# A change to a kernel

A Trainium2 kernel in raw Bass. Each change is traced through the code before it is run; then its result is given, and at the end why.

## The inputs

The reference program's inputs, by name, type and shape:

~~~text
L0_attn_x: float32 [8, 512, 128]
L0_attn_W_in: float32 [128, 1056]
L0_attn_A_log: float32 [32]
L0_attn_dt_bias: float32 [32]
L0_attn_B_norm_bias: float32 [1, 64]
L0_attn_C_norm_bias: float32 [1, 64]
L0_attn_W_out: float32 [256, 128]
L0_ffn_W_r: float32 [128, 128]
L0_ffn_W_k: float32 [128, 128]
L0_ffn_W_v: float32 [128, 128]
L0_ffn_mu_r: float32 [128]
L0_ffn_mu_k: float32 [128]
~~~

## The kernel

This version passes the check below. Parts that the changes do not touch are left out, as marked.

~~~python
from contextlib import ExitStack
import numpy as np
import concourse.bass as bass
from concourse import mybir
F32 = mybir.dt.float32
F32R = mybir.dt.float32r
I32 = mybir.dt.int32
ALU = mybir.AluOpType
ACT = mybir.ActivationFunctionType
AX_X = mybir.AxisListType.X
B, T, D = 8, 512, 128
L = 64
NC_ = T // L
NQ = B // 2
NT = NC_ * NQ
H, P, R, N = 32, 8, 2, 64
DI = H * P
G3 = R + 1
O_BC, O_Z, O_X, O_S = 0, G3 * N, G3 * N + DI, G3 * N + DI + DI * R
NS = 3 * H
WCOLS = O_S + NS
AK = 8
MAX_A = 68.0 / (0.5 * L / 2)
EPS_LN, EPS_RMS = 1e-5, 1e-6
SCALE2_INV = float(N * R)
MAGIC = 1.5 * 2.0 ** 23
TWO_PI_HI = 6.28125
TWO_PI_LO = float(2 * np.pi - 6.28125)
PI_IN = 3.1415925
MOM = 6
FAC_STEPS = 3
FFN_STEPS = NT + 4 * NQ
FLAG_AT = 6
S_A, S_LN, S_CUM, F_AT = 1, 3, (5, 7), 10
CS_FIRST, CS_HALF, TABLES_AT = 15, 19, 23
TURN_STEPS = 6
SPLIT_AT = 20
FIRST_MOM = 5
CONSTS = ["ident", "centring", "shift", "edge", "masks", "tri", "ones", "centre", "other", "late", "early", "hot"]
# ... lines 40 to 59 left out
def build(nc, x, w_in, a_log, dt_bias, bc_bias, w_out, w_r, w_k, w_v, mu, consts, out, force_general=False):
    ctx = ExitStack()
    with ctx:
        def sb(name, *shape, dt=F32):
            return ctx.enter_context(nc.sbuf_tensor(name, list(shape), dt))
        def sem(name):
            return ctx.enter_context(nc.semaphore(name))
        def at(buf, i):
            if isinstance(i, int):
                return buf[:, i, :]
            return buf[:, bass.ds(i, 1), :].rearrange("p a n -> p (a n)")
        def wait_past(eng, semaphore, value):
            if not isinstance(value, int) or value > 0:
                eng.wait_ge(semaphore, value)
        def steps(eng, n, body, first=1):
            for k in range(first):
                body(k)
            with eng.Fori(first, n) as k:
                body(k)
# ... lines 79 to 109 left out
        halfn = sb("halfn", 128, 8)
        rs_all = sb("rs_all", 128, NT)
        eps_all = sb("eps_all", 128, NT)
        w_s = sb("w_s", 128, NS)
        rsn = sb("rsn", 128, 2)
        one = sb("one", 128, 1)
        def ps(n):
            return ctx.enter_context(nc.psum_tensor(f"bank{n}", [128, 512], F32))
        bank = [ps(n) for n in range(3)]
        pair = ctx.enter_context(nc.psum_tensor("pair", [128, R, 512], F32))
        bank += [pair[:, r, :] for r in range(R)] + [ps(n) for n in range(5, 8)]
        zbc_ps, x_ps = bank[0], bank[1]
        t_ps, inter_ps = bank[2][:, 0:DI], bank[2][:, DI:]
        yt_ps, scores = bank[3][:, 0:DI], pair[:, :, DI:DI + L]
        p_ps, o_ps, fk_ps = bank[5][:, 0:DI], bank[5][:, DI:DI + D], bank[5][:, DI + D:DI + D + H]
        y_ps, ffn_ps = bank[6][:, 0:DI], bank[7]
        def ffn_bank(name, c):
            return bank[{"t": 7, "k": 0, "r": 1, "v": 2}[name]] if c >= NC_ - 2 else ffn_ps
        def c_(name):
            return cm[:, CONSTS.index(name), :]
        s_x = [sem(f"x_loaded{c}") for c in range(NC_)]
# ... lines 131 to 138 left out
        a_st, a_mo, a_rs, a_tr, a_ev, a_mm, a_scaled, a_tanh, a_dt, a_exp = (sem(n) for n in (
            "a_stats", "a_moments", "a_rstd", "a_transposed", "a_evacuated", "a_projected", "a_scaled", "a_tanh",
            "a_dt", "a_exp"))
        s_eps = sem("eps_scaled")
        s_ws, s_wc, s_whi = sem("w_scalars_centred"), sem("w_in_centred"), sem("w_high")
        TURN_BANKS, SCALAR_BANKS, W_BANKS = (0, 1, 4, 5), (2, 3, 7), (6, 0)
        CUM_BANKS, DECAY_BANKS, ANGLE_BANKS, NEXT_BANKS = (6, 7), (2, 3), (4, 5), (6, 7)
        s2 = sem("tables_scalar")
        t_min, t_sig, t_clip, t_la, t_mdt, t_th, t_pre = (sem("table_" + n) for n in (
            "min", "sigmoid", "dt", "log_decay", "mean_dt", "theta", "prefix"))
        t_g, t_b = ([sem(f"table_{n}{j}") for j in range(2)] for n in ("g", "b"))
        t_turn = [sem(f"table_turns{j}") for j in range(2)]
        p_cum, p_decay, p_ang, p_next = (sem("sums_" + n) for n in ("decay", "to_next", "angles", "next_b"))
# ... lines 152 to 154 left out
        def scratch(n):
            return o_all[:].rearrange("p t d -> p (t d)")[:, n * NT * H:(n + 1) * NT * H]\
                .rearrange("p (t h) -> p t h", h=H)
# ... lines 158 to 161 left out
        def within(n):
            return not isinstance(n, int) or 0 <= n < NT
        def of_tile(buf, n):
            return buf[:, n:n + 1] if isinstance(n, int) else buf[:, bass.ds(n, 1)]
        def w2_of(n):
            if isinstance(n, int):
                return w2_all[:, n].rearrange("p a h -> p (a h)")
            return w2_all[:, bass.ds(n, 1)].rearrange("p t a h -> p (t a h)")
        def half(h):
            return slice(64 * h, 64 * h + 64)
        def carries(i):
            return not isinstance(i, int) or i < NT - NQ
        def flat(buf):
            return buf[:].rearrange("p t h -> p (t h)")
# ... lines 176 to 193 left out
        x1 = sb("x1", 128, 2, DI * R)
# ... lines 195 to 197 left out
        st = sb("st", 128, NQ, DI)
# ... lines 199 to 209 left out
        S = {n: sem(n) for n in names}
        G = {n: sem("g_" + n) for n in ("oh x1k fk_ps fk_sb s1 y_ps yk p_ps st zero own".split())}
        fst = sb("fst", 128, 2 * NQ, 6)
        fmo = sb("fmo", 128, 6, 2 * NQ)
        frs = sb("frs", 128, 2 * NQ)
        fnb = sb("fnb", 128, 2 * NQ)
# ... lines 216 to 221 left out
        kr = sb("kr", 128, B * L)
        ka = sb("ka", 128, B * L)
        th = sb("th", 128, NQ, D)
        wv_half = sb("wv_half", 128, D)
        ff = sb("ff", 128, NQ, D)
        f2 = sb("f2", 128, NQ, D)
        cnames = ("x1 stats mom pow norm_bias mom3 pow3 norm_bias3 normed tr_ps tr_sb carried shifted k_ps k_relu k_act r_ps th "
                  "v_ps f stats3 res outv").split()
        C = {n: sem("c_" + n) for n in cnames}
        s_mix = sem("mixing_weights")
        s_wo = sem("w_out_centred")
        stored = sem("stored")
        fac_v, fac_p = sem("factors_vector"), sem("factors_pool")
        def valid(c):
            return 0 <= c < NC_
        def tiles_in(c):
            return slice(c * NQ, c * NQ + NQ)
        def moments(dve, stats, mo, n, chain, base, eps):
            n = n if isinstance(n, slice) else slice(0, n)
            even, odd = stats[:, n, 1], stats[:, n, 4]
            nc.vector.tensor_tensor(mo[:, 0, n], even, odd, ALU.add).then_inc(chain, 1)
            nc.vector.tensor_tensor(mo[:, 1, n], even, odd, ALU.subtract).then_inc(chain, 1)
            nc.vector.tensor_tensor(mo[:, 2, n], stats[:, n, 2], stats[:, n, 5], ALU.add).then_inc(chain, 1)
            dve.wait_ge(chain, base + 2)
            nc.vector.tensor_tensor(mo[:, 3, n], mo[:, 1, n], mo[:, 1, n], ALU.mult).then_inc(chain, 1)
            dve.wait_ge(chain, base + 4)
            nc.vector.scalar_tensor_tensor(out=mo[:, 4, n], in0=mo[:, 3, n], scalar=float(D // 4),
                                           in1=mo[:, 2, n], op0=ALU.mult, op1=ALU.add).then_inc(chain, 1)
            dve.wait_ge(chain, base + 5)
            nc.vector.tensor_scalar(mo[:, 5, n], mo[:, 4, n], 1.0 / D, float(eps), ALU.mult, ALU.add).then_inc(chain, 1)
# ... lines 252 to 272 left out
        def _(pool):
# ... lines 274 to 286 left out
            def lower_part(n, par):
                pool.wait_ge(S["x_hi"], n + 1)
                if not isinstance(n, int) or n >= 2:
                    pool.wait_ge(S["x_ps"], n - 1)
                    pool.wait_ge(S["zbc_ps"], n - 1)
                nc.gpsimd.tensor_tensor(x_lo[:, par], at(xnT_all, n), x_hi[:, par].bitcast(F32),
                                        ALU.subtract).then_inc(S["x_lo"], 1)
# ... lines 294 to 308 left out
            def early(n, par):
                pool.wait_ge(S["sq_done"], n + 1)
                if isinstance(n, int) and n == 0:
                    pool.wait_ge(s_eps, 1)
                nc.gpsimd.tensor_tensor(mse[:], msb[:, par], of_tile(eps_all, n).broadcast_to([128, R]), ALU.add)\
                    .then_inc(S["mse_ready"], 1)
                pool.wait_ge(S["mse_ready"], n + 1)
                nc.gpsimd.tensor_tensor(rb[:, par], mse[:], halfn[:, 0:R], ALU.pow).then_inc(S["rb_ready"], 1)
# ... lines 317 to 326 left out
            def decayed_z(n, q):
                pool.wait_ge(S["z_silu"], n + 1)
                nc.gpsimd.tensor_tensor(zs[:, q].rearrange("p (h e) -> p h e", e=P),
                                        zs[:, q].rearrange("p (h e) -> p h e", e=P),
                                        at(ec_all, n).unsqueeze(2).broadcast_to([128, H, P]),
                                        ALU.mult).then_inc(S["zec_ready"], 1)
            def state(i, q):
                pool.wait_ge(S["p_added"], i + 1)
                pool.wait_ge(S["inter_ps"], i + 1)
                nc.gpsimd.tensor_tensor(st[:, q].rearrange("p (h e) -> p h e", e=P),
                                        sp[:].rearrange("p (h e) -> p h e", e=P),
                                        at(f_all, i).unsqueeze(2).broadcast_to([128, H, P]),
                                        ALU.mult).then_inc(S["st_ready"], 1)
            def factors(c):
                pool.wait_ge(fac_v, FAC_STEPS * (c + 1))
                nc.gpsimd.tensor_tensor(tokc[:, 7, tiles_in(c)], tokc[:, 6, tiles_in(c)], halfn[:, 0:NQ],
                                        ALU.pow).then_inc(fac_p, 1)
            def rstd2(c):
                pool.wait_ge(C["mom"], MOM * (c + 1))
                wait_past(pool, C["norm_bias"], c)
                wait_past(pool, C["normed"], c * NQ)
                nc.gpsimd.tensor_tensor(frs[:, 0:NQ], fmo[:, 5, 0:NQ], halfn[:, 0:NQ], ALU.pow).then_inc(C["pow"], 1)
            def rstd3(c):
                pool.wait_ge(C["mom3"], MOM * (c + 1))
                wait_past(pool, C["norm_bias3"], c)
                wait_past(pool, C["res"], c * NQ)
                nc.gpsimd.tensor_tensor(frs[:, NQ:], fmo[:, 5, NQ:], halfn[:, 0:NQ], ALU.pow).then_inc(C["pow3"], 1)
            def carry(c):
                if c == 0:
                    pool.wait_ge(S["st_zero"], 2)
                else:
                    pool.wait_ge(C["r_ps"], c)
                    pool.wait_ge(C["tr_sb"], c)
                nc.gpsimd.tensor_tensor(prevT[:, :, 0:1], curT[:, :, L - 1:L],
                                        one[:].unsqueeze(1).broadcast_to([128, B, 1]), ALU.mult).then_inc(C["carried"], 1)
            def ffn(n):
                c, q = divmod(n, NQ)
                if q == 1 and valid(c - 2):
                    carry(c - 2)
                if q == 2 and valid(c - 1):
                    factors(c - 1)
                if q == 2 and valid(c - 3):
                    rstd3(c - 3)
                if q == 3 and valid(c - 1):
                    rstd2(c - 1)
            def gated(n, q, par):
                pool.wait_ge(S["ysum_ready"], n + 1)
                if not isinstance(n, int) or n >= 2:
                    pool.wait_ge(S["yt_ps"], n - 1)
                    pool.wait_ge(S["ysq_done"], n - 1)
                nc.gpsimd.tensor_tensor(y[:, par], ysum[:, par], zs[:, q], ALU.mult).then_inc(S["y_ready"], 1)
            def step(n, q, general):
                if within(n + 3) and not (isinstance(n, int) and n + 3 < 2):
                    lower_part(n + 3, (q + 3) % 2)
                if within(n + 2):
                    early(n + 2, q % 2)
                if within(n):
                    gated(n, q, q % 2)
                if within(n + 2):
                    token_factors(n + 2, q % 2)
                    decayed_z(n + 2, (q + 2) % NQ)
                if within(n) and not general and carries(n):
                    state(n, q)
                ffn(n)
            def tiles(general):
                for n in range(-2, NT):
                    if n == NQ:
                        pool.wait_ge(S["weights"], 4)
                    step(n, n % NQ, general)
            pool.wait_ge(prep, FLAG_AT)
# ... lines 397 to 405 left out
        def _(act):
# ... lines 407 to 416 left out
            def evacuate(n):
                act.wait_ge(a_tr, n + 1)
                nc.scalar.activation(xnT_all[:, 4 * n:4 * n + 4], bank[TURN_BANKS[n % 4]][:], ACT.Copy).then_inc(a_ev, 1)
            def tanh_lam(k):
                act.wait_ge(a_scaled, 2 * (k + 1))
                t = slice(k * AK, k * AK + AK)
                nc.scalar.activation(b_all[:, t], s_all[:, t, H:2 * H], ACT.Tanh, scale=0.5).then_inc(a_tanh, 1)
            def exp_dt(k):
                act.wait_ge(a_dt, k + 1)
                dt = dt_all[:, k * AK:k * AK + AK]
                nc.scalar.activation(dt, dt, ACT.Exp).then_inc(a_exp, 1)
# ... lines 428 to 481 left out
            def rstd_of(n, par):
                nc.scalar.activation(rsn[:, par:par + 1], of_tile(rs_all, n), ACT.Copy).then_inc(S["rs_now"], 1)
            def x_gate(n, par):
                act.wait_ge(S["rs_now"], n + 1)
                act.wait_ge(S["x_ps"], n + 1)
                nc.scalar.activation(x_ps[:], x_ps[:], ACT.Silu, scale=rsn[:, par:par + 1]).then_inc(S["x_silu"], 1)
# ... lines 488 to 493 left out
            def turned(n, par):
                act.wait_ge(S["t_ps"], n + 1)
                nc.scalar.activation(bt[:, par].rearrange("p g m -> p (g m)"), t_ps, ACT.Copy).then_inc(S["t_sb"], 1)
            def late_yt(i):
                act.wait_ge(S["yt_ps"], i + 1)
                act.wait_ge(S["o_ps"], i)
                nc.scalar.activation(yt[:].rearrange("p k m -> p (k m)"), yt_ps, ACT.Copy).then_inc(S["yt_sb"], 1)
            def late_ysq(i, par):
                act.wait_ge(S["ysq_done"], i)
# ... lines 503 to 505 left out
            def late_o(i):
                act.wait_ge(S["o_ps"], i + 1)
                nc.scalar.activation(at(o_all, i), o_ps, ACT.Copy)
                act.wait_ge(S["o_sb"], i)
                nc.scalar.activation(junk_o[:], o_ps, ACT.Square, scale=float(D) ** -0.5,
                                     accum_out=at(osq_all, i)).then_inc(S["o_sb"], 1)
            def state_part(n, par):
                act.wait_ge(S["inter_ps"], n + 1)
                if not isinstance(n, int) or n >= 2:
                    act.wait_ge(S["ysum_ready"], n - 1)
                nc.scalar.activation(zt[:, par], inter_ps, ACT.Copy).then_inc(S["zt_sb"], 1)
            def empty_ffn_bank(n):
                c, q = divmod(n, NQ)
                if q == 0 and valid(c - 3):
                    gate_r(c - 3)
                if q == 2 and valid(c - 2):
                    turned_x(c - 2)
                if q == 3 and valid(c - 2):
                    k_relu(c - 2)
            def step(n, q):
                if within(n - 2):
                    late_o(n - 2)
                if within(n + 1):
                    x_gate(n + 1, (q + 1) % 2)
                    turned(n + 1, (q + 1) % 2)
                if within(n + 3) and not (isinstance(n, int) and n + 3 < 2):
                    copy_in(n + 3, (q + 3) % 2)
                empty_ffn_bank(n)
                if within(n - 1):
                    late_yt(n - 1)
                if within(n):
                    state_part(n, q % 2)
                if within(n + 2):
                    squares(n + 2, q % 2)
                    rstd_of(n + 2, q % 2)
                    z_gate(n + 2, (q + 2) % NQ)
                if within(n - 1):
                    late_ysq(n - 1, (q + 1) % 2)
            def normed(c):
                act.wait_ge(C["norm_bias"], c + 1)
                wait_past(act, C["tr_ps"], c)
                for q in range(NQ):
                    nc.scalar.activation(xn2[:, q], x_all[:, c * NQ + q], ACT.Identity, scale=frs[:, q:q + 1],
                                         bias=fnb[:, q:q + 1]).then_inc(C["normed"], 1)
            def gate_r(c):
                act.wait_ge(C["r_ps"], c + 1)
                wait_past(act, C["f"], c * NQ)
                nc.scalar.activation(th[:].rearrange("p q d -> p (q d)"), ffn_bank("r", c)[:], ACT.Tanh,
                                     scale=0.5).then_inc(C["th"], 1)
            def turned_x(c):
                act.wait_ge(C["tr_ps"], c + 1)
                act.wait_ge(C["carried"], c + 1)
                wait_past(act, C["r_ps"], c)
                x_t = ffn_bank("t", c)[:].rearrange("p (b l) -> p b l", b=B)
                nc.scalar.activation(curT[:], x_t, ACT.Copy).then_inc(C["tr_sb"], 1)
                nc.scalar.activation(prevT[:, :, 1:], x_t[:, :, 0:L - 1], ACT.Copy).then_inc(C["shifted"], 1)
            def k_relu(c):
                act.wait_ge(C["k_ps"], c + 1)
                wait_past(act, C["k_act"], c)
                nc.scalar.activation(kr[:], ffn_bank("k", c)[:], ACT.Relu).then_inc(C["k_relu"], 1)
            def k_square(c):
                act.wait_ge(C["k_relu"], c + 1)
                wait_past(act, C["v_ps"], c)
                nc.scalar.activation(ka[:], kr[:], ACT.Square).then_inc(C["k_act"], 1)
            def outputs(c):
                act.wait_ge(C["norm_bias3"], c + 1)
                for q in range(NQ):
                    act.wait_ge(C["res"], c * NQ + q + 1)
                    nc.scalar.activation(o_all[:, c * NQ + q], f2[:, q], ACT.Identity,
                                         bias=fnb[:, NQ + q:NQ + q + 1]).then_inc(C["outv"], 1)
            def ffn(n):
                c, q = divmod(n, NQ)
                if q == 0 and valid(c - 2):
                    normed(c - 2)
                if q == 1 and valid(c - 4):
                    outputs(c - 4)
                if q == 3 and valid(c - 2):
                    k_square(c - 2)
            act.wait_ge(S["st_zero"], 2)
            for n in range(-2, FFN_STEPS):
                step(n, n % NQ)
                ffn(n)
                if n < 0:
                    cos_sin(0, slice(NQ, NT // 2), range(2 * n + 4, 2 * n + 6))
# ... lines 590 to 592 left out
        def _(pe):
# ... lines 594 to 610 left out
            def centre_w(j):
                pe.wait_ge(s_wp, 16)
                nc.tensor.matmul(bank[W_BANKS[j]][:, 0:480], c_("centring"), w_sb[:, 480 * j:480 * j + 480], start=True,
                                 stop=True).then_inc(s_wc, 1)
# ... lines 615 to 644 left out
            E = NQ * H
# ... lines 646 to 684 left out
                pe.wait_ge(S["t_sb"], n)
                pe.wait_ge(S["zt_sb"], max(n - 1, 0))
                for k in range(2):
                    mm = nc.tensor.transpose(t_ps[:, 128 * k:128 * k + 128],
                                             turned_bc[:, q, k:k + 2].rearrange("p g n -> p (g n)"), c_("ident"))
                mm.then_inc(S["t_ps"], 1)
            def score(n, par):
                pe.wait_ge(S["t_sb"], n + 1)
                pe.wait_ge(S["sg_ready"], n)
                wait_past(pe, S["yt_sb"], n - 1)
                for r in range(R):
                    for h in range(2):
                        mm = nc.tensor.matmul(scores[half(h), r], bt[half(r), par, r, half(h)],
                                              bt[half(r), par, 1 - r, half(h)], start=True, stop=True)
                mm.then_inc(S["sg_ps"], 1)
            def rx(buf, r):
                return buf.rearrange("p (h r e) -> p r h e", r=R, e=P)[:, r]
# ... lines 702 to 706 left out
            def from_state(to, par, state):
                for h in range(2):
                    mm = nc.tensor.matmul(to[half(h)], bt[half(1 - h), par, h, half(h)], state[half(1 - h)], start=True,
                                          stop=True)
                return mm
# ... lines 712 to 716 left out
            def mix(n, q, par):
                if n >= NQ:
                    pe.wait_ge(S["st_ready"], n - NQ + 1)
                else:
                    pe.wait_ge(S["st_zero"], 2)
                    pe.wait_ge(t_turn[1], 3)
                pe.wait_ge(S["t_sb"], min(n + 2, NT))
                from_state(inter_ps, par, st[:, q]).then_inc(S["inter_ps"], 1)
                pe.wait_ge(S["x1_ready"], n + 1)
                wait_past(pe, S["o_sb"], n - 1)
                pe.wait_ge(S["ysum_ready"], n)
                pe.wait_ge(S["sg_ready"], n + 1)
                pe.wait_ge(S["p_added"], min(n, NT - NQ))
                for r in range(R):
                    within_chunk(0, r, x1[:, par], start=(r == 0), stop=False)
                    if carries(n):
                        mm = new_state(r, q, x1[:, par])
                if carries(n):
                    mm.then_inc(S["p_ps"], 1)
                pe.wait_ge(S["xg_ready"], n + 1)
                for r in range(R):
                    mm = within_chunk(1, r, xg[:, par], start=False, stop=(r == R - 1))
                mm.then_inc(S["y_ps"], 1)
            def mix_general(i, q, par):
                def gate():
                    nc.tensor.matmul(scores[:, 1, 0:1], c_("ident"), one[:], start=True, stop=True)
                def token(t):
                    n = i * L + t
                    pe.wait_ge(G["oh"], n + 1)
                    wait_past(pe, G["fk_sb"], n)
                    wait_past(pe, G["st"], n)
                    nc.tensor.matmul(fk_ps, oh[:], s_all[:, i, 0:H], start=True, stop=True)\
                        .then_inc(G["fk_ps"], 1)
                    pe.wait_ge(G["s1"], n + 1)
                    wait_past(pe, G["yk"], n)
                    gate()
                    from_state(y_ps, par, sk[:]).then_inc(G["y_ps"], 1)
                    pe.wait_ge(G["x1k"], n + 1)
                    wait_past(pe, G["st"], n)
                    gate()
                    for r in range(R):
                        mm = new_state(r, q, xk[:])
                    mm.then_inc(G["p_ps"], 1)
                pe.wait_ge(S["sg_ready"], i + 1)
                pe.wait_ge(S["x1_ready"], i + 1)
                pe.wait_ge(S["xg_ready"], i + 1)
                pe.wait_ge(S["ysum_ready"], i)
                pe.wait_ge(S["t_sb"], min(i + 2, NT))
                wait_past(pe, G["st"], i * L)
                if i == 0:
                    pe.wait_ge(t_turn[1], 3)
                wait_past(pe, S["o_sb"], i - 1)
                from_state(inter_ps, par, st[:, q]).then_inc(S["inter_ps"], 1)
                steps(pe, L, token, first=1 if i == 0 else 0)
                pe.wait_ge(G["yk"], (i + 1) * L)
                for r in range(R):
                    mm = within_chunk(1, r, xg[:, par], start=(r == 0), stop=(r == R - 1))
                mm.then_inc(S["y_ps"], 1)
            def y_turn(i, par):
                pe.wait_ge(S["y_ready"], i + 1)
                pe.wait_ge(S["sg_ready"], min(i + 2, NT))
                for k in range(2):
                    mm = nc.tensor.transpose(yt_ps[:, k * 128:k * 128 + 128], y[:, par, k * 128:k * 128 + 128],
                                             c_("ident"))
                mm.then_inc(S["yt_ps"], 1)
            def y_out(i, general):
                pe.wait_ge(S["yt_sb"], i + 1)
                if general:
                    pe.wait_ge(G["st"], min(i + 2, NT) * L)
                else:
                    pe.wait_ge(S["p_added"], min(i + 2, NT - NQ))
                pe.wait_ge(S["o_sb"], i)
                if i == 0:
                    pe.wait_ge(s_wo, 4)
                for k in range(2):
                    mm = nc.tensor.matmul(o_ps, yt[:, k], wo_sb[:, k], start=(k == 0), stop=(k == 1))
                mm.then_inc(S["o_ps"], 1)
            cur = curT[:].rearrange("p b l -> p (b l)")
            prev = prevT[:].rearrange("p b l -> p (b l)")
            def turn_normed(c):
                pe.wait_ge(C["normed"], c * NQ + NQ)
                if c == 0:
                    pe.wait_ge(S["weights"], 4)
                else:
                    pe.wait_ge(C["f"], c * NQ)
                for q in range(NQ):
                    mm = nc.tensor.transpose(ffn_bank("t", c)[:, q * 128:q * 128 + 128], xn2[:, q], c_("ident"))
                mm.then_inc(C["tr_ps"], 1)
            def project_k(c):
                pe.wait_ge(C["tr_sb"], c + 1)
                pe.wait_ge(C["carried"], c + 1)
                pe.wait_ge(C["shifted"], c + 1)
                if c == 0:
                    pe.wait_ge(s_mix, 6)
                else:
                    pe.wait_ge(C["k_relu"], c)
                nc.tensor.matmul(ffn_bank("k", c)[:], w_cur[:, 0], cur, start=True, stop=False)
                nc.tensor.matmul(ffn_bank("k", c)[:], w_prev[:, 0], prev, start=False, stop=True).then_inc(C["k_ps"], 1)
            def project_r(c):
                r_ps = ffn_bank("r", c)
                wait_past(pe, C["th"], c)
                if r_ps is ffn_ps:
                    pe.wait_ge(C["k_relu"], c + 1)
                for q in range(NQ):
                    nc.tensor.matmul(r_ps[:, q * D:q * D + D], cur[:, q * 128:q * 128 + 128], w_cur[:, 1],
                                     start=True, stop=False)
                    mm = nc.tensor.matmul(r_ps[:, q * D:q * D + D], prev[:, q * 128:q * 128 + 128], w_prev[:, 1],
                                          start=False, stop=True)
                mm.then_inc(C["r_ps"], 1)
            def project_v(c):
                v_ps = ffn_bank("v", c)
                pe.wait_ge(C["k_act"], c + 1)
                if v_ps is ffn_ps:
                    pe.wait_ge(C["th"], c + 1)
                else:
                    pe.wait_ge(C["f"], c * NQ)
                for q in range(NQ):
                    mm = nc.tensor.matmul(v_ps[:, q * D:q * D + D], ka[:, q * 128:q * 128 + 128], wv_half[:],
                                          start=True, stop=True)
                mm.then_inc(C["v_ps"], 1)
            def ffn(n):
                c, q = divmod(n, NQ)
                if q == 0 and valid(c - 3):
                    project_v(c - 3)
                if q == 1 and valid(c - 2):
                    turn_normed(c - 2)
                if q == 2 and valid(c - 2):
                    project_k(c - 2)
                if q == 3 and valid(c - 2):
                    project_r(c - 2)
            def step(n, general):
                q, par, other = n % NQ, n % 2, (n + 1) % 2
                if 0 < n + 1 < NT:
                    project_x(n + 1, other)
                if n + 1 < NT:
                    turn(n + 1, (n + 1) % NQ)
                if n + 2 < NT:
                    project_bc(n + 2, par)
                if within(n - 1):
                    y_turn(n - 1, other)
                if within(n):
                    (mix_general if general else mix)(n, q, par)
                if n + 1 < NT:
                    score(n + 1, other)
                if within(n - 1):
                    y_out(n - 1, general)
                ffn(n)
            def tiles(general):
                for n in range(-1, NT + 1):
                    step(n, general)
            pe.wait_ge(s_w2, 16 * 6)
            pe.wait_ge(s_split, 2)
# ... lines 869 to 878 left out
        def _(dve):
# ... lines 880 to 1011 left out
            def biased(n):
                dve.wait_ge(S["zbc_ps"], n + 1)
                vec.tensor_tensor(bc[:], zbc_ps[:, 0:G3 * N], bcb_sb[:], ALU.mult).then_inc(S["bc_ready"], 1)
# ... lines 1015 to 1031 left out
            def mask(n):
                dve.wait_ge(S["sg_ps"], n + 1)
                vec.tensor_tensor(sg[:], scores.unsqueeze(1).broadcast_to([128, 2, R, L]),
                                  c_("masks").rearrange("p (a m) -> p a m", a=2).unsqueeze(2)
                                  .broadcast_to([128, 2, R, L]), ALU.mult).then_inc(S["sg_ready"], 1)
            def state(i, q):
                dve.wait_ge(S["p_ps"], i + 1)
                dve.wait_ge(S["st_ready"], i)
                vec.tensor_tensor(sp[:], p_ps, st[:, q], ALU.add).then_inc(S["p_added"], 1)
            def summed_y(n, par, general):
                dve.wait_ge(S["y_ps"], n + 1)
                if not general:
                    dve.wait_ge(S["zt_sb"], n + 1)
                if not isinstance(n, int) or n >= 2:
                    dve.wait_ge(S["y_ready"], n - 1)
                vec.tensor_tensor(ysum[:, par], y_ps, yk[:] if general else zt[:, par],
                                  ALU.add).then_inc(S["ysum_ready"], 1)
            def tokens_general(i, q, par):
                dve.wait_ge(S["ysum_ready"], i)
                dve.wait_ge(S["x1_ready"], i + 1)
                vec.memset(yk[:], 0.0).then_inc(G["zero"], 1)
                def token(t):
                    n = i * L + t
                    hot = cm[:, CONSTS.index("hot"), bass.ds(t, 1) if not isinstance(t, int) else slice(t, t + 1)]
                    wait_past(dve, G["fk_ps"], n)
                    vec.tensor_scalar(oh[:], c_("other"), hot, None, ALU.mult).then_inc(G["oh"], 1)
                    wait_past(dve, G["p_ps"], n)
                    vec.tensor_scalar(xk[:], x1[:, par], hot, None, ALU.mult).then_inc(G["x1k"], 1)
                    dve.wait_ge(G["fk_ps"], n + 1)
                    vec.tensor_copy(fk[:], fk_ps).then_inc(G["fk_sb"], 1)
                    dve.wait_ge(G["fk_sb"], n + 1)
                    wait_past(dve, G["st"], n)
                    wait_past(dve, G["y_ps"], n)
                    vec.tensor_tensor(sk[:].rearrange("p (h e) -> p h e", e=P), st[:, q].rearrange("p (h e) -> p h e", e=P),
                                      fk[:].unsqueeze(2).broadcast_to([128, H, P]), ALU.mult).then_inc(G["s1"], 1)
                    dve.wait_ge(G["y_ps"], n + 1)
                    wait_past(dve, G["yk"], n)
                    dve.wait_ge(G["zero"], i + 1)
                    vec.scalar_tensor_tensor(out=yk[:], in0=y_ps, scalar=hot, in1=yk[:], op0=ALU.mult,
                                             op1=ALU.add).then_inc(G["yk"], 1)
                    dve.wait_ge(G["p_ps"], n + 1)
                    dve.wait_ge(G["s1"], n + 1)
                    vec.tensor_tensor(st[:, q], p_ps, sk[:], ALU.add).then_inc(G["st"], 1)
                steps(dve, L, token, first=1 if isinstance(i, int) and i == 0 else 0)
                dve.wait_ge(G["yk"], (i + 1) * L)
            def factor_terms(c):
                t = tiles_in(c)
                dve.wait_ge(S["o_sb"], c * NQ + NQ)
                dve.wait_ge(S["ysq_done"], c * NQ + NQ)
                vec.scalar_tensor_tensor(out=tokc[:, 1, t], in0=ysq_all[:, t, 0], scalar=EPS_LN, in1=osq_all[:, t, 0],
                                         op0=ALU.mult, op1=ALU.add).then_inc(fac_v, 1)
                vec.tensor_tensor(tokc[:, 2, t], csq_all[:, t, 0], eps_all[:, t], ALU.add).then_inc(fac_v, 1)
                dve.wait_ge(fac_v, FAC_STEPS * c + 2)
                vec.scalar_tensor_tensor(out=tokc[:, 6, t], in0=tokc[:, 2, t], scalar=EPS_LN * EPS_RMS * SCALE2_INV,
                                         in1=tokc[:, 1, t], op0=ALU.mult, op1=ALU.add).then_inc(fac_v, 1)
            def residual(c):
                dve.wait_ge(fac_p, c + 1)
                for q in range(NQ):
                    i = c * NQ + q
                    vec.scalar_tensor_tensor(out=x_all[:, i], in0=o_all[:, i], scalar=tokc[:, 7, i:i + 1],
                                             in1=x_all[:, i], op0=ALU.mult, op1=ALU.add).then_inc(C["x1"], 1)
            def stats2(c):
                for q in range(NQ):
                    dve.wait_ge(C["x1"], c * NQ + q + 1)
                    vec.bn_stats(fst[:, q], x_all[:, c * NQ + q]).then_inc(C["stats"], 1)
            def moments2(c):
                wait_past(dve, C["norm_bias"], c)
                wait_past(dve, C["pow"], c)
                dve.wait_ge(C["stats"], c * NQ + NQ)
                moments(dve, fst, fmo, slice(0, NQ), C["mom"], c * MOM, EPS_LN)
            def norm_bias(c):
                dve.wait_ge(C["pow"], c + 1)
                wait_past(dve, C["normed"], c * NQ)
                vec.scalar_tensor_tensor(out=fnb[:, 0:NQ], in0=fmo[:, 0, 0:NQ], scalar=-0.5, in1=frs[:, 0:NQ],
                                         op0=ALU.mult, op1=ALU.mult).then_inc(C["norm_bias"], 1)
            def gated_v(c):
                dve.wait_ge(C["th"], c + 1)
                dve.wait_ge(C["v_ps"], c + 1)
                wait_past(dve, C["res"], c * NQ)
                for q in range(NQ):
                    vec.scalar_tensor_tensor(out=ff[:, q], in0=th[:, q], scalar=1.0, in1=ffn_bank("v", c)[:, q * D:q * D + D],
                                             op0=ALU.add, op1=ALU.mult).then_inc(C["f"], 1)
                for q in range(NQ):
                    dve.wait_ge(C["f"], c * NQ + q + 1)
                    vec.bn_stats(fst[:, NQ + q], ff[:, q]).then_inc(C["stats3"], 1)
            def moments3(c):
                wait_past(dve, C["norm_bias3"], c)
                wait_past(dve, C["pow3"], c)
                dve.wait_ge(C["stats3"], c * NQ + NQ)
                moments(dve, fst, fmo, slice(NQ, 2 * NQ), C["mom3"], c * MOM, EPS_LN)
            def last_residual(c):
                dve.wait_ge(C["pow3"], c + 1)
                wait_past(dve, C["outv"], c * NQ)
                vec.scalar_tensor_tensor(out=fnb[:, NQ:], in0=fmo[:, 0, NQ:], scalar=-0.5, in1=frs[:, NQ:],
                                         op0=ALU.mult, op1=ALU.mult).then_inc(C["norm_bias3"], 1)
                for q in range(NQ):
                    vec.scalar_tensor_tensor(out=f2[:, q], in0=ff[:, q], scalar=frs[:, NQ + q:NQ + q + 1],
                                             in1=x_all[:, c * NQ + q], op0=ALU.mult, op1=ALU.add).then_inc(C["res"], 1)
            def ffn(n):
                c, q = divmod(n, NQ)
                if q == 0 and valid(c - 2):
                    norm_bias(c - 2)
                if q == 0 and valid(c - 4):
                    last_residual(c - 4)
                if q == 1 and valid(c - 3):
                    gated_v(c - 3)
                if q == 2 and valid(c - 1):
                    factor_terms(c - 1)
                if q == 2 and valid(c - 3):
                    moments3(c - 3)
                if q == 3 and valid(c - 1):
                    residual(c - 1)
                    stats2(c - 1)
                    moments2(c - 1)
            def step(n, q, general):
                if within(n - 1):
                    if general:
                        tokens_general(n - 1, (q - 1) % NQ, (q + 1) % 2)
                    elif carries(n - 1):
                        state(n - 1, (q - 1) % NQ)
                    summed_y(n - 1, (q + 1) % 2, general)
                if within(n):
                    mask(n)
                ffn(n)
                if within(n + 1):
                    weighted_x(n + 1, (q + 1) % 2, 0)
                if within(n + 2) and not (isinstance(n, int) and n == -2):
                    biased(n + 2)
                if within(n + 1):
                    weighted_x(n + 1, (q + 1) % 2, 1)
                if within(n + 2):
                    rotations(n + 2, (q + 2) % NQ)
            biased(0)
            def tiles(general):
                token_weights(0)
                dve.wait_ge(s2, CS_FIRST)
                step(-2, NQ - 2, general)
                whole_turns(1)
                step(-1, NQ - 1, general)
                token_weights(1)
                step(0, 0, general)
                sine_cosine_angles(1)
                step(1, 1, general)
                dve.wait_ge(s2, CS_HALF)
                step(2, 2, general)
                mixing_weights()
                step(3, 3, general)
                dve.wait_ge(s2, TABLES_AT)
                for n in range(NQ, NT + 1):
                    step(n, n % NQ, general)
# ... lines 1182 to 1189 left out
def kernel(L0_attn_x, L0_attn_W_in, L0_attn_A_log, L0_attn_dt_bias, L0_attn_B_norm_bias, L0_attn_C_norm_bias,
# ... lines 1191 to 1211 left out
    args = [nc.dram_tensor(n, a.shape, mybir.dt.from_np(a.dtype), kind="ExternalInput").ap() for n, a in arrays.items()]
    out = nc.dram_tensor("out", (B, T, D), F32, kind="ExternalOutput").ap()
# ... lines 1214 to 1217 left out
~~~

## The check

Each version is built for the chip and then run in the instruction-level simulator with its race detector on. The run must end, and the outputs must be finite and agree with the reference within bounds. A version can fail by a data race, a semaphore race, a deadlock, NaN or inf, wrong values, a read of memory that it has not written, or a refusal by the build. The simulator fills memory that was never written with NaN and refuses most reads of bytes that still belong to an earlier tile.

## Change 1, to the kernel above

~~~diff
--- before.py
+++ after.py
@@ -29,7 +29,7 @@
 PI_IN = 3.1415925
 MOM = 6
 FAC_STEPS = 3
-FFN_STEPS = NT + 4 * NQ
+FFN_STEPS = NT + 3 * NQ + 2
 FLAG_AT = 6
 S_A, S_LN, S_CUM, F_AT = 1, 3, (5, 7), 10
 CS_FIRST, CS_HALF, TABLES_AT = 15, 19, 23
@@ -115,13 +115,13 @@
         one = sb("one", 128, 1)
         def ps(n):
             return ctx.enter_context(nc.psum_tensor(f"bank{n}", [128, 512], F32))
-        bank = [ps(n) for n in range(3)]
+        bank = [ps(n) for n in range(4)]
         pair = ctx.enter_context(nc.psum_tensor("pair", [128, R, 512], F32))
-        bank += [pair[:, r, :] for r in range(R)] + [ps(n) for n in range(5, 8)]
+        bank += [pair[:, r, :] for r in range(R)] + [ps(n) for n in range(6, 8)]
         zbc_ps, x_ps = bank[0], bank[1]
         t_ps, inter_ps = bank[2][:, 0:DI], bank[2][:, DI:]
-        yt_ps, scores = bank[3][:, 0:DI], pair[:, :, DI:DI + L]
-        p_ps, o_ps, fk_ps = bank[5][:, 0:DI], bank[5][:, DI:DI + D], bank[5][:, DI + D:DI + D + H]
+        yt_ps, o_ps, fk_ps = bank[3][:, 0:DI], bank[3][:, DI:DI + D], bank[3][:, DI + D:DI + D + H]
+        p_ps, scores = bank[4][:, 0:DI], pair[:, :, DI:DI + L]
         y_ps, ffn_ps = bank[6][:, 0:DI], bank[7]
         def ffn_bank(name, c):
             return bank[{"t": 7, "k": 0, "r": 1, "v": 2}[name]] if c >= NC_ - 2 else ffn_ps
@@ -225,7 +225,7 @@
         wv_half = sb("wv_half", 128, D)
         ff = sb("ff", 128, NQ, D)
         f2 = sb("f2", 128, NQ, D)
-        cnames = ("x1 stats mom pow norm_bias mom3 pow3 norm_bias3 normed tr_ps tr_sb carried shifted k_ps k_relu k_act r_ps th "
+        cnames = ("x1 stats mom pow norm_bias normed tr_ps tr_sb carried shifted k_ps k_relu k_act r_ps th "
                   "v_ps f stats3 res outv").split()
         C = {n: sem("c_" + n) for n in cnames}
         s_mix = sem("mixing_weights")
@@ -236,6 +236,8 @@
             return 0 <= c < NC_
         def tiles_in(c):
             return slice(c * NQ, c * NQ + NQ)
+        def parts_of(c):
+            return slice(0 if valid(c - 2) else NQ, 2 * NQ if valid(c - 4) else NQ)
         def moments(dve, stats, mo, n, chain, base, eps):
             n = n if isinstance(n, slice) else slice(0, n)
             even, odd = stats[:, n, 1], stats[:, n, 4]
@@ -341,16 +343,13 @@
                 pool.wait_ge(fac_v, FAC_STEPS * (c + 1))
                 nc.gpsimd.tensor_tensor(tokc[:, 7, tiles_in(c)], tokc[:, 6, tiles_in(c)], halfn[:, 0:NQ],
                                         ALU.pow).then_inc(fac_p, 1)
-            def rstd2(c):
-                pool.wait_ge(C["mom"], MOM * (c + 1))
-                wait_past(pool, C["norm_bias"], c)
-                wait_past(pool, C["normed"], c * NQ)
-                nc.gpsimd.tensor_tensor(frs[:, 0:NQ], fmo[:, 5, 0:NQ], halfn[:, 0:NQ], ALU.pow).then_inc(C["pow"], 1)
-            def rstd3(c):
-                pool.wait_ge(C["mom3"], MOM * (c + 1))
-                wait_past(pool, C["norm_bias3"], c)
-                wait_past(pool, C["res"], c * NQ)
-                nc.gpsimd.tensor_tensor(frs[:, NQ:], fmo[:, 5, NQ:], halfn[:, 0:NQ], ALU.pow).then_inc(C["pow3"], 1)
+            def rstd(c):
+                pool.wait_ge(C["mom"], MOM * (c - 1))
+                wait_past(pool, C["norm_bias"], c - 2)
+                wait_past(pool, C["normed"], min(c - 2, NC_) * NQ)
+                wait_past(pool, C["res"], (c - 4) * NQ)
+                nc.gpsimd.tensor_tensor(frs[:, parts_of(c)], fmo[:, 5, parts_of(c)], halfn[:, parts_of(c)], ALU.pow)\
+                    .then_inc(C["pow"], 1)
             def carry(c):
                 if c == 0:
                     pool.wait_ge(S["st_zero"], 2)
@@ -361,14 +360,12 @@
                                         one[:].unsqueeze(1).broadcast_to([128, B, 1]), ALU.mult).then_inc(C["carried"], 1)
             def ffn(n):
                 c, q = divmod(n, NQ)
+                if q == 0 and (valid(c - 2) or valid(c - 4)):
+                    rstd(c)
                 if q == 1 and valid(c - 2):
                     carry(c - 2)
                 if q == 2 and valid(c - 1):
                     factors(c - 1)
-                if q == 2 and valid(c - 3):
-                    rstd3(c - 3)
-                if q == 3 and valid(c - 1):
-                    rstd2(c - 1)
             def gated(n, q, par):
                 pool.wait_ge(S["ysum_ready"], n + 1)
                 if not isinstance(n, int) or n >= 2:
@@ -378,6 +375,7 @@
             def step(n, q, general):
                 if within(n + 3) and not (isinstance(n, int) and n + 3 < 2):
                     lower_part(n + 3, (q + 3) % 2)
+                ffn(n)
                 if within(n + 2):
                     early(n + 2, q % 2)
                 if within(n):
@@ -387,7 +385,6 @@
                     decayed_z(n + 2, (q + 2) % NQ)
                 if within(n) and not general and carries(n):
                     state(n, q)
-                ffn(n)
             def tiles(general):
                 for n in range(-2, NT):
                     if n == NQ:
@@ -517,11 +514,11 @@
             def empty_ffn_bank(n):
                 c, q = divmod(n, NQ)
                 if q == 0 and valid(c - 3):
+                    k_relu(c - 3)
+                if q == 1 and valid(c - 3):
                     gate_r(c - 3)
-                if q == 2 and valid(c - 2):
+                if q == 3 and valid(c - 2):
                     turned_x(c - 2)
-                if q == 3 and valid(c - 2):
-                    k_relu(c - 2)
             def step(n, q):
                 if within(n - 2):
                     late_o(n - 2)
@@ -568,19 +565,19 @@
                 wait_past(act, C["v_ps"], c)
                 nc.scalar.activation(ka[:], kr[:], ACT.Square).then_inc(C["k_act"], 1)
             def outputs(c):
-                act.wait_ge(C["norm_bias3"], c + 1)
+                act.wait_ge(C["norm_bias"], c + 3)
                 for q in range(NQ):
                     act.wait_ge(C["res"], c * NQ + q + 1)
                     nc.scalar.activation(o_all[:, c * NQ + q], f2[:, q], ACT.Identity,
                                          bias=fnb[:, NQ + q:NQ + q + 1]).then_inc(C["outv"], 1)
             def ffn(n):
                 c, q = divmod(n, NQ)
-                if q == 0 and valid(c - 2):
+                if q == 0 and valid(c - 3):
+                    k_square(c - 3)
+                if q == 1 and valid(c - 2):
                     normed(c - 2)
                 if q == 1 and valid(c - 4):
                     outputs(c - 4)
-                if q == 3 and valid(c - 2):
-                    k_square(c - 2)
             act.wait_ge(S["st_zero"], 2)
             for n in range(-2, FFN_STEPS):
                 step(n, n % NQ)
@@ -688,10 +685,13 @@
                     mm = nc.tensor.transpose(t_ps[:, 128 * k:128 * k + 128],
                                              turned_bc[:, q, k:k + 2].rearrange("p g n -> p (g n)"), c_("ident"))
                 mm.then_inc(S["t_ps"], 1)
-            def score(n, par):
+            def score(n, par, general):
                 pe.wait_ge(S["t_sb"], n + 1)
                 pe.wait_ge(S["sg_ready"], n)
-                wait_past(pe, S["yt_sb"], n - 1)
+                if general:
+                    wait_past(pe, G["st"], n * L)
+                else:
+                    wait_past(pe, S["p_ps"], min(n, NT - NQ))
                 for r in range(R):
                     for h in range(2):
                         mm = nc.tensor.matmul(scores[half(h), r], bt[half(r), par, r, half(h)],
@@ -723,7 +723,6 @@
                 pe.wait_ge(S["t_sb"], min(n + 2, NT))
                 from_state(inter_ps, par, st[:, q]).then_inc(S["inter_ps"], 1)
                 pe.wait_ge(S["x1_ready"], n + 1)
-                wait_past(pe, S["o_sb"], n - 1)
                 pe.wait_ge(S["ysum_ready"], n)
                 pe.wait_ge(S["sg_ready"], n + 1)
                 pe.wait_ge(S["p_added"], min(n, NT - NQ))
@@ -765,7 +764,7 @@
                 wait_past(pe, G["st"], i * L)
                 if i == 0:
                     pe.wait_ge(t_turn[1], 3)
-                wait_past(pe, S["o_sb"], i - 1)
+                pe.wait_ge(S["yt_sb"], i)
                 from_state(inter_ps, par, st[:, q]).then_inc(S["inter_ps"], 1)
                 steps(pe, L, token, first=1 if i == 0 else 0)
                 pe.wait_ge(G["yk"], (i + 1) * L)
@@ -774,18 +773,13 @@
                 mm.then_inc(S["y_ps"], 1)
             def y_turn(i, par):
                 pe.wait_ge(S["y_ready"], i + 1)
-                pe.wait_ge(S["sg_ready"], min(i + 2, NT))
+                pe.wait_ge(S["o_sb"], i)
                 for k in range(2):
                     mm = nc.tensor.transpose(yt_ps[:, k * 128:k * 128 + 128], y[:, par, k * 128:k * 128 + 128],
                                              c_("ident"))
                 mm.then_inc(S["yt_ps"], 1)
-            def y_out(i, general):
+            def y_out(i):
                 pe.wait_ge(S["yt_sb"], i + 1)
-                if general:
-                    pe.wait_ge(G["st"], min(i + 2, NT) * L)
-                else:
-                    pe.wait_ge(S["p_added"], min(i + 2, NT - NQ))
-                pe.wait_ge(S["o_sb"], i)
                 if i == 0:
                     pe.wait_ge(s_wo, 4)
                 for k in range(2):
@@ -837,13 +831,13 @@
             def ffn(n):
                 c, q = divmod(n, NQ)
                 if q == 0 and valid(c - 3):
+                    project_r(c - 3)
+                if q == 1 and valid(c - 3):
                     project_v(c - 3)
-                if q == 1 and valid(c - 2):
+                if q == 2 and valid(c - 2):
                     turn_normed(c - 2)
-                if q == 2 and valid(c - 2):
+                if q == 3 and valid(c - 2):
                     project_k(c - 2)
-                if q == 3 and valid(c - 2):
-                    project_r(c - 2)
             def step(n, general):
                 q, par, other = n % NQ, n % 2, (n + 1) % 2
                 if 0 < n + 1 < NT:
@@ -857,9 +851,9 @@
                 if within(n):
                     (mix_general if general else mix)(n, q, par)
                 if n + 1 < NT:
-                    score(n + 1, other)
+                    score(n + 1, other, general)
                 if within(n - 1):
-                    y_out(n - 1, general)
+                    y_out(n - 1)
                 ffn(n)
             def tiles(general):
                 for n in range(-1, NT + 1):
@@ -1036,6 +1030,7 @@
                                   .broadcast_to([128, 2, R, L]), ALU.mult).then_inc(S["sg_ready"], 1)
             def state(i, q):
                 dve.wait_ge(S["p_ps"], i + 1)
+                dve.wait_ge(S["sg_ps"], i + 2)
                 dve.wait_ge(S["st_ready"], i)
                 vec.tensor_tensor(sp[:], p_ps, st[:, q], ALU.add).then_inc(S["p_added"], 1)
             def summed_y(n, par, general):
@@ -1094,16 +1089,19 @@
                 for q in range(NQ):
                     dve.wait_ge(C["x1"], c * NQ + q + 1)
                     vec.bn_stats(fst[:, q], x_all[:, c * NQ + q]).then_inc(C["stats"], 1)
-            def moments2(c):
-                wait_past(dve, C["norm_bias"], c)
-                wait_past(dve, C["pow"], c)
-                dve.wait_ge(C["stats"], c * NQ + NQ)
-                moments(dve, fst, fmo, slice(0, NQ), C["mom"], c * MOM, EPS_LN)
-            def norm_bias(c):
-                dve.wait_ge(C["pow"], c + 1)
-                wait_past(dve, C["normed"], c * NQ)
-                vec.scalar_tensor_tensor(out=fnb[:, 0:NQ], in0=fmo[:, 0, 0:NQ], scalar=-0.5, in1=frs[:, 0:NQ],
-                                         op0=ALU.mult, op1=ALU.mult).then_inc(C["norm_bias"], 1)
+            def both_moments(c):
+                wait_past(dve, C["norm_bias"], c - 2)
+                wait_past(dve, C["pow"], c - 2)
+                dve.wait_ge(C["stats"], min(c - 1, NC_) * NQ)
+                wait_past(dve, C["stats3"], (c - 3) * NQ)
+                moments(dve, fst, fmo, parts_of(c), C["mom"], (c - 2) * MOM, EPS_LN)
+            def norm_biases(c):
+                dve.wait_ge(C["pow"], c - 1)
+                wait_past(dve, C["normed"], min(c - 2, NC_) * NQ)
+                wait_past(dve, C["outv"], (c - 4) * NQ)
+                n = parts_of(c)
+                vec.scalar_tensor_tensor(out=fnb[:, n], in0=fmo[:, 0, n], scalar=-0.5, in1=frs[:, n], op0=ALU.mult,
+                                         op1=ALU.mult).then_inc(C["norm_bias"], 1)
             def gated_v(c):
                 dve.wait_ge(C["th"], c + 1)
                 dve.wait_ge(C["v_ps"], c + 1)
@@ -1114,42 +1112,34 @@
                 for q in range(NQ):
                     dve.wait_ge(C["f"], c * NQ + q + 1)
                     vec.bn_stats(fst[:, NQ + q], ff[:, q]).then_inc(C["stats3"], 1)
-            def moments3(c):
-                wait_past(dve, C["norm_bias3"], c)
-                wait_past(dve, C["pow3"], c)
-                dve.wait_ge(C["stats3"], c * NQ + NQ)
-                moments(dve, fst, fmo, slice(NQ, 2 * NQ), C["mom3"], c * MOM, EPS_LN)
             def last_residual(c):
-                dve.wait_ge(C["pow3"], c + 1)
+                dve.wait_ge(C["pow"], c + 3)
                 wait_past(dve, C["outv"], c * NQ)
-                vec.scalar_tensor_tensor(out=fnb[:, NQ:], in0=fmo[:, 0, NQ:], scalar=-0.5, in1=frs[:, NQ:],
-                                         op0=ALU.mult, op1=ALU.mult).then_inc(C["norm_bias3"], 1)
                 for q in range(NQ):
                     vec.scalar_tensor_tensor(out=f2[:, q], in0=ff[:, q], scalar=frs[:, NQ + q:NQ + q + 1],
                                              in1=x_all[:, c * NQ + q], op0=ALU.mult, op1=ALU.add).then_inc(C["res"], 1)
             def ffn(n):
                 c, q = divmod(n, NQ)
-                if q == 0 and valid(c - 2):
-                    norm_bias(c - 2)
-                if q == 0 and valid(c - 4):
+                if q == 0 and (valid(c - 2) or valid(c - 4)):
+                    both_moments(c)
+                if q == 1 and (valid(c - 2) or valid(c - 4)):
+                    norm_biases(c)
+                if q == 1 and valid(c - 4):
                     last_residual(c - 4)
-                if q == 1 and valid(c - 3):
-                    gated_v(c - 3)
                 if q == 2 and valid(c - 1):
                     factor_terms(c - 1)
                 if q == 2 and valid(c - 3):
-                    moments3(c - 3)
+                    gated_v(c - 3)
                 if q == 3 and valid(c - 1):
                     residual(c - 1)
                     stats2(c - 1)
-                    moments2(c - 1)
             def step(n, q, general):
                 if within(n - 1):
                     if general:
                         tokens_general(n - 1, (q - 1) % NQ, (q + 1) % 2)
-                    elif carries(n - 1):
+                    summed_y(n - 1, (q + 1) % 2, general)
+                    if not general and carries(n - 1):
                         state(n - 1, (q - 1) % NQ)
-                    summed_y(n - 1, (q + 1) % 2, general)
                 if within(n):
                     mask(n)
                 ffn(n)
~~~

### Trace

1. The hunks in order.
   - FFN_STEPS goes from 48 to 46.
   - Bank map: `bank[3]` becomes its own tensor, `pair` becomes `bank[4]` and `bank[5]`. `yt_ps`, `o_ps` and `fk_ps` share bank 3. `p_ps` is in bank 4, `scores` in banks 4 and 5 (columns 256 to 319).
   - Semaphores mom3, pow3 and norm_bias3 go; `parts_of` is added.
   - Pool: rstd2 and rstd3 become `rstd(c)` at q 0, and `ffn` moves before `early`.
   - ACT: k_relu, gate_r, turned_x, k_square, normed and outputs move in the step table.
   - PE: `score` waits for p_ps or G st instead of yt_sb; `mix` drops o_sb; `mix_general` takes yt_sb; `y_turn` takes o_sb; `y_out` drops two waits; ffn stages move.
   - DVE: `state` waits sg_ps and follows `summed_y`; moments and norm biases are merged.

2. FFN_STEPS. The last trip is n = 45, so c = 11, q = 1. There `last_residual(7)` and `outputs(7)` run, and `rstd(11)` runs at 44. Every last stage fits.

3. Merged moments counts. Calls run for c = 2 to 11.
   - c = 2: slice 0:4, base 0, then `C["mom"], MOM * (c - 1)` = 6.
   - c = 4: slice 0:8, base 12, mom 18; stats3 must be 4, given by `gated_v(0)` at step 14, before step 16.
   - c = 11: slice 4:8, base 54, mom 60; stats `min(c - 1, NC_) * NQ` = 32; stats3 32 from `gated_v(7)` at step 42.
   All counts are reachable and each names exactly the last producer.

4. Does `rstd(c)` overwrite frs too early? Its readers are `norm_biases(c-1)` (the (c-2)th increment), `normed(c-3)` (up to 4(c-2)) and `last_residual(c-5)` (up to 4(c-4)). Those three counts are the ones waited for. For fnb, `norm_biases` waits normed and outv with the same counts. fmo is protected by norm_bias and pow at c-2. halfn is 8 wide; its fill is not printed.

5. Could the earlier Pool `ffn` deadlock? At n = 16 `rstd(4)` waits for DVE step 16, placed after `mask(16)`. That needs `score(16)` of PE step 15, which needs `gated(14)` through `y_turn(14)`, from Pool step 14. `state(15)` needs st_ready 15, from Pool step 14. Neither leads to Pool step 16. `carry(2)` at 17 needs `project_r(1)` of PE step 16 and `k_relu(1)` of ACT step 16, which likewise precede.

6. FFN bank 7. Order per chunk: transpose, turned_x, k, k_relu, r, gate_r, v, gated_v. `project_k` waits tr_sb and shifted, `project_r` waits k_relu, `project_v` waits th, and the next `turn_normed` waits f. For chunks 6 and 7 the banks 0, 1 and 2 are free of tile work by step 35. The moves keep PE, ACT and DVE apart here.

7. Bank 3. `y_turn(i)` waits `S["o_sb"], i`, so late_o(i-1) has read. `y_out(i)` waits yt_sb i+1. In the general path fk_ps is written after `S["yt_sb"], i`, and `y_out` follows the G yk wait closing all tokens. Each handover in bank 3 has a wait.

8. Banks 4 and 5 in steady state. `mix(n)` writes p_ps after sg_ready n+1 (mask(n) read) and p_added n. `score(n+1)` writes bank 4 after mix(n), since it waits for p_ps n+1, and DVE `state(n)` waits sg_ps n+2, so it reads when that score is done. `score(n+2)` waits sg_ready n+2, issued after `state(n)` on DVE, a strict FIFO by the Trainium skill's PSUM page. Closed; at n = 27 the count is 29, within 32.

9. The start: who held bank 5 before `scores` did? `ANGLE_BANKS` is (4, 5) and holds the angle sums during preparation. Before the change, `scores` lay in banks 3 and 4, and bank 5 was first written in the tile loop by `mix` (p_ps), guarded for n < NQ by `pe.wait_ge(t_turn[1], 3)`. `mix_general` has the same wait at i == 0. So t_turn[1] reaching 3 is what releases the second angle bank, the one of half j = 1.

10. First trips after the change. PE starts with `step(-1)`: `project_x` is skipped, `turn(0)`, `project_bc(1)`, then `score(0)`. `score(0)` waits t_sb 1 and sg_ready 0; p_ps with min(0, 28) = 0 is skipped by `wait_past`, as is G st. It then writes `scores[half(h), r]` for r = 0 and 1: bank 4 and bank 5. The only printed t_turn[1] wait is in `mix(0)`, one PE step later.

11. Does t_sb 1 imply that bank 5 has been read? t_sb 1 comes from `turned(0)` after `turn(0)`, fed by `turned_bc`, which `rotations(0)` fills. DVE runs `step(-2, ...)`, whose last line calls `rotations(n + 2)` = rotations(0), and only then `whole_turns(1)`. So the chain to `score(0)` starts before `whole_turns(1)`. Nothing printed runs from that call to PE step -1; `project_bc(1)` precedes score(0), and the printed `biased(0)` comes even before step(-2). The bodies of `whole_turns`, `angle_sums`, `rotations` and `project_bc` are left out.

12. Size check: one half of the angles is NT/2 * H = 16 * 32 = 512 fp32 values per partition, one whole bank, so columns 256 to 319 of bank 5 are angle data too. PE would write over them, or touch the bank while VectorE reads it. The PSUM page of the Trainium skill says a TensorE write and a VectorE read of one bank and quadrant at once is a collision, disjoint columns included. `scores` covers all four quadrants.

13. Would bank 4 have the same trouble? Its half is j = 0, and `rotations(0)` uses angles of tile 0, which come from that half, so t_sb 1 orders it. `scores` held this bank before the change too. Only bank 5 is newly exposed.

14. Weighing. The FFN rescheduling and the bank 3 and 4 handovers close. The open fault is `score(0)` writing bank 5 with no order against `whole_turns(1)`, since the t_turn[1] wait stayed in `mix` and `mix_general`. The race detector should report the unordered access before the overwritten angles could show as wrong values. The remaining doubt is an unseen PE wait before step -1. Forecast: a data race on PSUM bank 5.

Verdict before the run: it fails with a data race (chance of passing: 14 in 100).

### Result

The version failed with a data race.

~~~text
PsumBankConflict: PSUM bank conflict (core 0): PE WRITE(pair) and the earlier DVE READ(pair) both use PSUM bank 5, partitions 0-31, and nothing orders them: the earlier instruction is DVE instruction #109 and engine PE is only synchronized with DVE instructions through #106.
Prior Instruction I-7488 : DVE TensorScalarPtr wait:S[table_turns1]>=2 out=[dt.float32@o_all_set+2560:[[4096, 128], [1, 512]]] in=[dt.float32@o_all_set+1536:[[4096, 128], [1, 512]], -6.28125, dt.float32@pair_set+512:[[1024, 128], [1, 512]]] op0=AluOpType.mult reverse0=False op1=AluOpType.add reverse1=False apply_transpose=False is_tensor_scalar_addr=False is_scalar_tensor_tensor=True is_tensor_tensor_scan=False negate_second_output=False  update:S[table_turns1]++1
Current Instruction I-2973 :  PE Matmult out=[dt.float32@pair_set+768:[[1024, 64], [1, 64]]] in=[dt.float32@bt_set+32768:[[512, 64], [1, 64]], dt.float32@bt_set+32896:[[512, 64], [1, 64]]] start_tensor_calc=True stop_tensor_calc=True tile_size=(64, 64) tile_position=(64, 0) 
~~~

## Trying a fix

Steps 9 to 11 found this. DVE #109 is the current read of bank 5 that lifts `table_turns1` from 2 to 3; PE, ordered only through #106, writes `pair` +768, row r = 1 of `scores`. `score(0)` needs the `t_turn[1]` wait in both modes.

~~~diff
--- before.py
+++ after.py
@@ -687,4 +687,6 @@
                 mm.then_inc(S["t_ps"], 1)
             def score(n, par, general):
+                if n == 0:
+                    pe.wait_ge(t_turn[1], 3)
                 pe.wait_ge(S["t_sb"], n + 1)
                 pe.wait_ge(S["sg_ready"], n)
~~~

The third increment of `t_turn[1]` comes from the read in the message, so waiting for 3 orders `score(0)` behind it. DVE makes it before step -1, while `mask(0)` comes in step 0, so no cycle shows in printed code. The main risk is a fault that the first race hid, in the merged moments, the Pool order or a left-out user of a bank; the traced counts for these close. Chance of passing: 84 in 100.

The patched version passed the check.

The run confirms the missing order: with `pe.wait_ge(t_turn[1], 3)` in `score(0)` the check passes; the patched version was not run on a chip. The patch cures the fault and keeps the bank map. It gives up any overlap of `score(0)` with `whole_turns(1)`. That the read of the message stands in `whole_turns(1)`, and so comes before DVE step -1, is inferred from the order of the calls, since the body of `whole_turns` is left out. "DVE #109 is the current read" is wrong: the message calls it the earlier instruction, and the PE matmul is the current one.

## Why change 1 failed

When another engine takes over a PSUM bank, its first access must be ordered, by a wait or through a chain of waits, behind the old user's last access to the same quadrants. Before the change the `t_turn[1]` wait in `mix(0)`, or in `mix_general` at i == 0, protected bank 5, which held `p_ps`, `o_ps` and `fk_ps`. The change made `scores` its first tile-loop user, ahead of that wait.

A run on a chip could go wrong too. By the Trainium skill's PSUM page, a TensorE write and a VectorE read of one bank and quadrant at once raise an error and can corrupt the read, and the write can also replace angles that are not yet read.

The trace in hindsight. Two details are false, and neither bears on the verdict. Step 1 lists `outputs` among the ACT stages that move, but it stays at `q == 1` with `c - 4`, and only its wait changes. Step 10 calls the `t_turn[1]` wait in `mix(0)` the only printed one, but `mix_general` has it too, as step 9 says. Steps 9 to 12 decided it. Steps 9 and 12 inferred, with the bodies left out, that bank 5 holds half 1 as one full bank; the message's operands settle that. The doubt that step 14 names, an unseen PE wait before step -1 that would cover this read, is settled too. Step 8's handover of banks 4 and 5 in the steady state was not reached by the failing run; the patched version, which adds only the wait at n == 0, met it without complaint.

To carry over. When a change moves a buffer to another PSUM bank, check who used that bank during preparation and whether the new first access is ordered behind that user's last one, directly or through a chain of waits; the wait that gave this order may still stand before the old first writer.
